# A change to a kernel

A Trainium2 kernel in raw Bass. Each change is traced through the code before it is run; then its result is given, and at the end why.

## The inputs

The reference program's inputs, by name, type and shape:

~~~text
x: float32 [8, 128, 256]
ctx_2048: float32 [8, 128, 256]
L0_xattn_ssm_kernel: float32 [16, 256]
L0_xattn_D: float32 [16]
L0_ffn_wq_gate: int32 [704, 256]
L0_ffn_s_gate: float32 [704]
L0_ffn_wq_up: int32 [704, 256]
L0_ffn_s_up: float32 [704]
L0_ffn_wq_down: int32 [256, 704]
L0_ffn_s_down: float32 [256]
~~~

## The kernel

This version passes the check below.

~~~python
from contextlib import ExitStack
import concourse.bass as bass
from concourse import mybir
F32 = mybir.dt.float32
F32R = mybir.dt.float32r
F16 = mybir.dt.float16
I32 = mybir.dt.int32
ALU = mybir.AluOpType
ACT = mybir.ActivationFunctionType
P = 128
B, H, C, L = 8, 16, 8, 256
HID = 704
ZERO_POINT = 128.0
EPS = 1e-5
HALVES = L // P
EXT = C + C // 2
PAIRS = C * (C // 2) + C // 2
COLS = B * PAIRS
TILE_HEADS = P // (B * C)
BLOCK_HEADS = 2 * TILE_HEADS
TILES = H // TILE_HEADS
BLOCKS = H // BLOCK_HEADS
ROWS = 2 * P
CHUNKS = -(-HID // P)
WARM_UP = 20
CHANNEL = B * TILE_HEADS
SPARE = 3 * CHANNEL
BACK = 4 * P + SPARE
CROSS = BACK + 3 * (P + SPARE)
TERMS = CROSS + P
SLOT_AT = [0, P, 2 * P, 3 * P, BACK, BACK + P + SPARE, BACK + 2 * (P + SPARE), CROSS]
def view(ap, offset, dims):
    return bass.AP(ap.tensor, ap.offset + offset, [list(ap.ap[0])] + [list(d) for d in dims])
def chunk_size(t):
    return min(P, HID - t * P)
def build(nc, x, ctx_ext, taps, skip, wg_t, s_gate, wu_t, s_up, wd_t, s_down, taps_pad, out):
    with ExitStack() as ctx:
        def sb(name, shape, dt=F32):
            return ctx.enter_context(nc.sbuf_tensor(name, shape, dt))
        def sem(name):
            return ctx.enter_context(nc.semaphore(name))
        x_sb = sb("x_sb", [P, TILES, L])
        k_ext = sb("k_ext", [P, H, HALVES, EXT * B])
        products = sb("products", [P, H, HALVES * COLS])
        windows = sb("windows", [P, BLOCK_HEADS, L])
        toeplitz = sb("toeplitz", [P, BLOCK_HEADS, L])
        taps_sb = sb("taps_sb", [H, P + L])
        skip_all = sb("skip_all", [P, H])
        anti = sb("anti", [P, P])
        skip_sb = sb("skip_sb", [H, 1])
        ident = sb("ident", [P, P])
        zeros = sb("zeros", [P, 2 * P], F16)
        q_rows = sb("q_rows", [P, 2, L])
        q_ext = sb("q_ext", [P, 2, TILE_HEADS * HALVES * EXT * B])
        terms = sb("terms", [P, 2, HALVES * TERMS])
        ident16 = sb("ident16", [P, P], F16)
        f_rows = sb("f_rows", [P, 2, L])
        f_row_parts = sb("f_row_parts", [P, 2, 2, L], F16)
        f_parts = sb("f_parts", [P, 2, HALVES, ROWS], F16)
        stats_q = sb("stats_q", [P, TILES, 6])
        moments_q = sb("moments_q", [P, TILES, 2])
        variance_q = sb("variance_q", [P, TILES])
        rstd_q = sb("rstd_q", [P, TILES])
        stats_f = sb("stats_f", [P, 2, 6])
        moments_f = sb("moments_f", [P, 2, 2])
        variance_f = sb("variance_f", [P, 2])
        rstd_f = sb("rstd_f", [P, 2])
        minus_half = sb("minus_half", [P, TILES])
        wg_int = sb("wg_int", [P, HALVES, HID], I32)
        wu_int = sb("wu_int", [P, HALVES, HID], I32)
        wd_int = sb("wd_int", [P, CHUNKS, L], I32)
        wg = sb("wg", [P, HALVES, HID], F16)
        wu = sb("wu", [P, HALVES, HID], F16)
        wd = sb("wd", [P, CHUNKS, L], F32R)
        sg_sb = sb("sg_sb", [P, CHUNKS])
        su_sb = sb("su_sb", [P, CHUNKS])
        sd_sb = sb("sd_sb", [P, L])
        gate_act = sb("gate_act", [P, CHUNKS, ROWS])
        hidden = sb("hidden", [P, CHUNKS, ROWS])
        h_hi = sb("h_hi", [P, CHUNKS, ROWS], F32R)
        h_lo = sb("h_lo", [P, CHUNKS, ROWS], F32R)
        ffn_out = sb("ffn_out", [P, 2, L])
        BANK = 512
        conv = [ctx.enter_context(nc.psum_tensor(f"conv{n}", [P, 2 * BANK], F32)) for n in range(2)]
        HALF0 = BANK - COLS
        turn = ctx.enter_context(nc.psum_tensor("turn", [P, BANK], F32))
        turn16 = turn[:, :].bitcast(F16).rearrange("p (n c l) -> p n c l", n=4, c=HALVES)[:, 0:2]
        gate_up = [ctx.enter_context(nc.psum_tensor(f"gate_up{n}", [P, 2, ROWS], F32)) for n in range(2)]
        down = ctx.enter_context(nc.psum_tensor("down", [P, 2, L], F32))
        taps_loaded = sem("taps_loaded")
        taps_ready = sem("taps_ready")
        taps_stored = sem("taps_stored")
        windows_loaded = [sem("window0_loaded"), sem("windows_loaded")]
        skip_loaded = sem("skip_loaded")
        windows_ready = sem("windows_ready")
        toeplitz_loaded = [sem(f"toeplitz_loaded{s}") for s in range(BLOCK_HEADS)]
        x0_loaded, x_loaded = sem("x0_loaded"), sem("x_loaded")
        k_loaded = [sem("k_head0_loaded"), sem("k_block0_loaded"), sem("k_block1_loaded"), sem("k_loaded")]
        w_loaded = [sem("wg_loaded"), sem("wu_loaded"), sem("wd_loaded")]
        w_ready = sem("w_ready")
        zeros_ready = sem("zeros_ready")
        ident_zeroed, ident_ready, anti_ready = sem("ident_zeroed"), sem("ident_ready"), sem("anti_ready")
        first_made = sem("first_made")
        made = sem("made")
        conv_done = sem("conv_done")
        half_ready = sem("half_ready")
        q_stats = sem("q_stats")
        q_moments = sem("q_moments")
        q_variance = sem("q_variance")
        q_rstd = sem("q_rstd")
        q_normed = sem("q_normed")
        q_turned = sem("q_turned")
        q_ready = sem("q_ready")
        terms_ready = sem("terms_ready")
        summed = sem("summed")
        x1_steps = sem("x1_steps")
        f_rstd = sem("f_rstd")
        f_steps = sem("f_steps")
        f_normed = sem("f_normed")
        f_turned = sem("f_turned")
        f_ready = sem("f_ready")
        gate_up_done = sem("gate_up_done")
        gate_act_ready = sem("gate_act_ready")
        hidden_ready = sem("hidden_ready")
        h_hi_ready = sem("h_hi_ready")
        h_lo_ready = sem("h_lo_ready")
        chunk_down = sem("chunk_down")
        waited = sem("waited")
        out_scaled = sem("out_scaled")
        out_ready = sem("out_ready")
        out_stored = sem("out_stored")
        credited = (chunk_down, hidden_ready, h_lo_ready, out_ready, out_scaled)
        def wait(eng, semaphore, per_block, block, offset):
            credit = 1 if semaphore in credited else 0
            if not isinstance(block, int) or per_block * block + offset > 0:
                eng.wait_ge(semaphore, block * per_block + (offset + credit))
        def wait_place(eng, semaphore, per_block, block, offset):
            wait(eng, semaphore, per_block, block, offset if isinstance(block, int) else max(offset, 0))
        def multiply_pairs(eng, n, done):
            k = k_ext[:, bass.ds(n, 1)]
            o = products[:, bass.ds(n, 1)]
            eng.tensor_tensor(
                view(o, 0, [[COLS, HALVES], [C * B, 4], [1, C * B]]),
                view(k, 0, [[EXT * B, HALVES], [0, 4], [1, C * B]]),
                view(k, 0, [[EXT * B, HALVES], [B, 4], [1, C * B]]), ALU.mult)
            eng.tensor_tensor(
                view(o, 4 * C * B, [[COLS, HALVES], [1, 4 * B]]),
                view(k, 0, [[EXT * B, HALVES], [1, 4 * B]]),
                view(k, 4 * B, [[EXT * B, HALVES], [1, 4 * B]]), ALU.mult).then_inc(done, 1)
        def subtract_high(eng, i, t):
            m = chunk_size(t)
            wait(eng, h_hi_ready, CHUNKS, i, t + 1)
            wait_place(eng, chunk_down, CHUNKS, i, t + 1 - CHUNKS)
            eng.tensor_tensor(h_lo[0:m, t, :], hidden[0:m, t, :], h_hi[0:m, t, :],
                              ALU.subtract).then_inc(h_lo_ready, 1)
        def add_ffn(eng, i, r):
            x1 = x_sb[:, bass.ds(i * 2 + r, 1), :]
            wait(eng, out_scaled, 2, i, r + 1)
            eng.tensor_tensor(x1, x1, ffn_out[:, r:r + 1, :], ALU.add).then_inc(out_ready, 1)
        def gate_up_of(i, t):
            if isinstance(i, int) and i == BLOCKS - 1 and t >= 2:
                n, half = divmod(t - 2, 2)
                return conv[n][:, half * BANK:(half + 1) * BANK].rearrange("p (n l) -> p n l", n=2)
            return gate_up[t % 2][:, :, :]
        block = ctx.enter_context(nc.Block())
        @block.sync
        def _(sp):
            def load_toeplitz(i, s):
                src = bass.AP(taps_pad.tensor, (i * BLOCK_HEADS + s) * (P + L) + 1, [[1, P], [1, L]])
                sp.dma_start(toeplitz[:, s, :], src).then_inc(toeplitz_loaded[s], 16)
            def store(i, r):
                wait(sp, out_ready, 2, i, r + 1)
                sp.dma_start(out_at(i, r), x_at(i, r)).then_inc(out_stored, 16)
            def out_at(i, r):
                return out[bass.ds((i * 2 + r) * P, P), :]
            def x_at(i, r):
                return x_sb[:, bass.ds(i * 2 + r, 1), :]
            sp.dma_start(k_ext[:, 0:1], ctx_ext[:, 0:1]).then_inc(k_loaded[0], 16)
            sp.dma_start(skip_all[:, :], skip.rearrange("h a -> (h a)").partition_broadcast(P)).then_inc(skip_loaded, 16)
            sp.dma_start(k_ext[:, 1:BLOCK_HEADS], ctx_ext[:, 1:BLOCK_HEADS]).then_inc(k_loaded[1], 16)
            sp.dma_start(windows[:, 1:, :],
                         bass.AP(taps.tensor, P + L + 1, [[1, P], [P + L, BLOCK_HEADS - 1], [1, L]]))\
                .then_inc(windows_loaded[1], 16)
            sp.dma_start(taps_sb[:, :], taps).then_inc(taps_loaded, 16)
            sp.dma_start(skip_sb[:, :], skip).then_inc(taps_loaded, 16)
            heads = slice(BLOCK_HEADS, 2 * BLOCK_HEADS)
            sp.dma_start(k_ext[:, heads], ctx_ext[:, heads]).then_inc(k_loaded[2], 16)
            sp.dma_start(x_sb[:, 2:TILES, :], x[ROWS:, :].rearrange("(t p) l -> p t l", p=P)).then_inc(x_loaded, 16)
            sp.wait_ge(taps_ready, 1)
            sp.dma_start(taps_pad, taps_sb[:, :]).then_inc(taps_stored, 16)
            sp.wait_ge(taps_stored, 16)
            for s in range(BLOCK_HEADS):
                load_toeplitz(1, s)
            sp.dma_start(wg_int[:, :, :], wg_t.rearrange("(c p) n -> p c n", p=P)).then_inc(w_loaded[0], 16)
            sp.dma_start(wu_int[:, :, :], wu_t.rearrange("(c p) n -> p c n", p=P)).then_inc(w_loaded[1], 16)
            heads = slice(2 * BLOCK_HEADS, H)
            sp.dma_start(k_ext[:, heads], ctx_ext[:, heads]).then_inc(k_loaded[3], 16)
            full = (CHUNKS - 1) * P
            sp.dma_start(wd_int[:, 0:CHUNKS - 1, :],
                         wd_t[0:full, :].rearrange("(t p) n -> p t n", p=P)).then_inc(w_loaded[2], 16)
            sp.dma_start(wd_int[0:HID - full, CHUNKS - 1, :], wd_t[full:HID, :]).then_inc(w_loaded[2], 16)
            sp.dma_start(sg_sb[:, :], s_gate).then_inc(w_loaded[2], 16)
            sp.dma_start(su_sb[:, :], s_up).then_inc(w_loaded[2], 16)
            sp.dma_start(sd_sb[:, :], s_down.partition_broadcast(P)).then_inc(w_loaded[2], 16)
            def reload(i):
                for s in range(BLOCK_HEADS):
                    wait(sp, conv_done, BLOCK_HEADS, i, s + 1)
                    load_toeplitz(i + 1, s)
            with sp.Fori(1, BLOCKS - 1) as i:
                reload(i)
                store(i - 1, 0)
                store(i - 1, 1)
            for i in range(BLOCKS - 2, BLOCKS):
                store(i, 0)
                store(i, 1)
            sp.wait_ge(out_stored, 16 * TILES)
        @block.gpsimd
        def _(pool):
            for semaphore in credited:
                pool.sem_inc(semaphore, 1)
            nc.gpsimd.memset(minus_half[:, :], -0.5).then_inc(half_ready, 1)
            nc.gpsimd.memset(ident[:, :], 0.0).then_inc(ident_zeroed, 1)
            nc.gpsimd.memset(anti[:, :], 0.0).then_inc(ident_zeroed, 1)
            pool.wait_ge(half_ready, 1)
            pool.wait_ge(ident_zeroed, 2)
            nc.gpsimd.affine_select(out=anti[:, :], in_=anti[:, :], compare_op=ALU.not_equal, fill=1.0,
                                    base=1 - P, pattern=[[1, P]], channel_multiplier=1).then_inc(anti_ready, 1)
            nc.gpsimd.affine_select(out=ident[:, :], in_=ident[:, :], compare_op=ALU.not_equal, fill=1.0,
                                    base=0, pattern=[[-1, P]], channel_multiplier=1).then_inc(ident_ready, 1)
            pool.wait_ge(ident_ready, 1)
            nc.gpsimd.tensor_copy(ident16[:, :], ident[:, :]).then_inc(ident_ready, 1)
            def root(base, power, result, done):
                nc.gpsimd.tensor_tensor(result, base, power, ALU.pow).then_inc(done, 1)
            def root_q(tiles, count):
                pool.wait_ge(q_variance, count)
                root(variance_q[:, tiles], minus_half[:, tiles], rstd_q[:, tiles], q_rstd)
            def root_f(i, r):
                wait(pool, x1_steps, 8, i, 4 * r + 4)
                wait(pool, f_normed, 2, i, r - 1)
                root(variance_f[:, r:r + 1], minus_half[:, 0:1], rstd_f[:, r:r + 1], f_rstd)
            def low_hidden(i, t):
                subtract_high(nc.gpsimd, i, t)
            def make(n):
                multiply_pairs(nc.gpsimd, n, made)
            def step(i):
                n = BLOCK_HEADS * i + BLOCK_HEADS
                low_hidden(i - 1, 0)
                make(n)
                low_hidden(i - 1, 1)
                make(n + 1)
                root_f(i, 0)
                low_hidden(i - 1, 2)
                low_hidden(i - 1, 3)
                root_f(i, 1)
                low_hidden(i - 1, 4)
                make(n + 2)
                low_hidden(i - 1, 5)
                make(n + 3)
                add_ffn(nc.gpsimd, i - 1, 0)
                add_ffn(nc.gpsimd, i - 1, 1)
            def last_step(i):
                low_hidden(i - 1, 0)
                root_f(i, 0)
                low_hidden(i - 1, 1)
                root_f(i, 1)
                for t in range(2, CHUNKS):
                    low_hidden(i - 1, t)
                add_ffn(nc.gpsimd, i - 1, 0)
                add_ffn(nc.gpsimd, i - 1, 1)
            root_q(slice(0, 2), 1)
            pool.wait_ge(k_loaded[1], 16)
            make(2)
            make(3)
            pool.wait_ge(k_loaded[2], 16)
            make(4)
            make(5)
            root_f(0, 0)
            root_q(slice(2, 4), 2)
            make(6)
            root_f(0, 1)
            root_q(slice(4, TILES), 3)
            make(7)
            pool.wait_ge(k_loaded[3], 16)
            with pool.Fori(1, BLOCKS - 1) as i:
                step(i)
            last_step(BLOCKS - 1)
        @block.scalar
        def _(act):
            def evict_q(i, r):
                wait(act, q_turned, 2, i, r + 1)
                wait(act, terms_ready, BLOCK_HEADS, i, 2 * r + 2 - BLOCK_HEADS)
                o, src = q_ext[:, r, :], turn[:, :]
                half, head = EXT * B, HALVES * EXT * B
                nc.scalar.activation(
                    view(o, 0, [[head, TILE_HEADS], [half, HALVES], [1, C * B]]),
                    view(src, 0, [[1, TILE_HEADS], [P, HALVES], [TILE_HEADS, C * B]]), ACT.Copy)
                nc.scalar.activation(
                    view(o, C * B, [[head, TILE_HEADS], [half, HALVES], [1, 4 * B]]),
                    view(src, 0, [[1, TILE_HEADS], [P, HALVES], [TILE_HEADS, 4 * B]]),
                    ACT.Copy).then_inc(q_ready, 1)
            def evict_f(i, r):
                wait(act, f_turned, 2, i, r + 1)
                nc.scalar.activation(f_parts[:, :, :, r * P:(r + 1) * P], turn16, ACT.Copy).then_inc(f_ready, 1)
            def gate(i, t):
                m = chunk_size(t)
                wait(act, gate_up_done, CHUNKS, i, t + 1)
                wait_place(act, hidden_ready, CHUNKS, i, t + 1 - CHUNKS)
                nc.scalar.activation(gate_act[0:m, t, :], gate_up_of(i, t)[0:m, 0, :], ACT.Silu,
                                     scale=sg_sb[0:m, t:t + 1]).then_inc(gate_act_ready, 1)
            def hidden_high(i, t):
                m = chunk_size(t)
                wait(act, hidden_ready, CHUNKS, i, t + 1)
                wait_place(act, chunk_down, CHUNKS, i, t + 1 - CHUNKS)
                nc.scalar.activation(h_hi[0:m, t, :], hidden[0:m, t, :], ACT.Copy).then_inc(h_hi_ready, 1)
            def convert(weights, integers):
                return nc.scalar.activation(weights, integers, ACT.Copy, bias=-ZERO_POINT)
            def convert_gate_up():
                act.wait_ge(w_loaded[0], 16)
                convert(wg[:, :, :], wg_int[:, :, :])
                act.wait_ge(w_loaded[1], 16)
                convert(wu[:, :, :], wu_int[:, :, :]).then_inc(w_ready, 1)
            def convert_down():
                act.wait_ge(w_loaded[2], 5 * 16)
                convert(wd[:, 0:CHUNKS - 1, :], wd_int[:, 0:CHUNKS - 1, :])
                m = chunk_size(CHUNKS - 1)
                convert(wd[0:m, CHUNKS - 1, :], wd_int[0:m, CHUNKS - 1, :]).then_inc(w_ready, 1)
            def step(i, current, following):
                if current:
                    evict_q(i, 1)
                for t in range(CHUNKS - 1):
                    gate(i - 1, t)
                    hidden_high(i - 1, t)
                gate(i - 1, CHUNKS - 1)
                if current:
                    evict_f(i, 0)
                hidden_high(i - 1, CHUNKS - 1)
                if current:
                    evict_f(i, 1)
                if following:
                    evict_q(i + 1, 0)
            def last_ffn(i):
                gate(i, 0)
                for t in range(1, CHUNKS):
                    gate(i, t)
                    hidden_high(i, t - 1)
                hidden_high(i, CHUNKS - 1)
            act.dma_start(windows[:, 0, :], bass.AP(taps.tensor, 1, [[1, P], [1, L]])).then_inc(windows_loaded[0], 16)
            act.dma_start(x_sb[:, 0:2, :], x[0:ROWS, :].rearrange("(t p) l -> p t l", p=P)).then_inc(x0_loaded, 16)
            nc.scalar.preload_act_table(ACT.Silu)
            evict_q(0, 0)
            evict_q(0, 1)
            convert_gate_up()
            evict_f(0, 0)
            evict_f(0, 1)
            evict_q(1, 0)
            convert_down()
            with act.Fori(1, BLOCKS - 1) as i:
                step(i, True, True)
            step(BLOCKS - 1, True, False)
            last_ffn(BLOCKS - 1)
        @block.vector
        def _(dve):
            dve.memset(zeros[:, :], 0.0).then_inc(zeros_ready, 1)
            def first_window(s):
                dve.scalar_tensor_tensor(out=windows[:, s, 0:P], in0=anti[:, :], scalar=skip_all[:, s:s + 1],
                                         in1=windows[:, s, 0:P], op0=ALU.mult, op1=ALU.add).then_inc(windows_ready, 1)
            def tile_of(i, r):
                return x_sb[:, bass.ds(i * 2 + r, 1), :].rearrange("p t l -> p (t l)")
            def variances_q(tiles, count):
                for t in tiles:
                    last = dve.bn_stats(stats_q[:, t, :], x_sb[:, t, :])
                last.then_inc(q_stats, 1)
                dve.wait_ge(q_stats, count)
                for t in tiles:
                    last = dve.bn_aggr(moments_q[:, t, :], stats_q[:, t, :])
                last.then_inc(q_moments, 1)
                dve.wait_ge(q_moments, count)
                dve.tensor_scalar(variance_q[:, tiles[0]:tiles[-1] + 1],
                                  view(moments_q[:, tiles[0], :], 1, [[2, len(tiles)]]), EPS, None,
                                  ALU.add).then_inc(q_variance, 1)
            def norm_q(i, r):
                tile = bass.ds(i * 2 + r, 1)
                wait(dve, q_turned, 2, i, r - 1)
                dve.tensor_scalar(q_rows[:, r, :], tile_of(i, r),
                                  moments_q[:, tile, 0:1].rearrange("p t c -> p (t c)"), rstd_q[:, tile],
                                  ALU.subtract, ALU.mult).then_inc(q_normed, 1)
            def wait_apart(semaphore, per_block, i, offset):
                wait(dve, semaphore, per_block, i, offset)
                dve.sem_inc(waited, 1)
            def add_attention(i, r):
                x1 = tile_of(i, r)
                wait(dve, summed, 2, i, r + 1)
                dve.tensor_tensor(x1, x1, turn[:, 0:L], ALU.add).then_inc(x1_steps, 1)
                wait_apart(x1_steps, 8, i, 4 * r + 1)
                dve.bn_stats(stats_f[:, r, :], x1).then_inc(x1_steps, 1)
                wait_apart(x1_steps, 8, i, 4 * r + 2)
                dve.bn_aggr(moments_f[:, r, :], stats_f[:, r, :]).then_inc(x1_steps, 1)
                wait(dve, x1_steps, 8, i, 4 * r + 3)
                dve.tensor_scalar(variance_f[:, r:r + 1], moments_f[:, r, 1:2], EPS, None,
                                  ALU.add).then_inc(x1_steps, 1)
            def norm_f(i, r):
                wait(dve, f_rstd, 2, i, r + 1)
                dve.tensor_scalar(f_rows[:, r, :], tile_of(i, r), moments_f[:, r, 0:1], rstd_f[:, r:r + 1],
                                  ALU.subtract, ALU.mult).then_inc(f_steps, 1)
                wait(dve, f_steps, 4, i, 2 * r + 1)
                wait(dve, f_turned, 2, i, r - 1)
                dve.tensor_copy(f_row_parts[:, r, 0, :], f_rows[:, r, :]).then_inc(f_steps, 1)
                wait(dve, f_steps, 4, i, 2 * r + 2)
                dve.tensor_tensor(f_row_parts[:, r, 1, :], f_rows[:, r, :], f_row_parts[:, r, 0, :],
                                  ALU.subtract).then_inc(f_normed, 1)
            def multiply_terms(i, s):
                r, h = s // TILE_HEADS, s % TILE_HEADS
                wait(dve, conv_done, BLOCK_HEADS, i, s + 1)
                if h == 0:
                    wait(dve, q_ready, 2, i, r + 1)
                    wait(dve, summed, 2, i, r - 1)
                y = conv[s % 2][:, :]
                q = q_ext[:, r, :]
                z = terms[:, r, :]
                half = EXT * B
                q0 = h * HALVES * half
                to = TILE_HEADS
                dve.tensor_tensor(view(z, h, [[TERMS, HALVES], [P, 4], [to, C * B]]),
                                  view(y, HALF0, [[COLS, HALVES], [C * B, 4], [1, C * B]]),
                                  view(q, q0, [[half, HALVES], [B, 4], [1, C * B]]), ALU.mult)
                dve.tensor_tensor(view(z, h + BACK + CHANNEL,
                                       [[TERMS, HALVES], [P + SPARE + CHANNEL, 3], [to, C * B]]),
                                  view(y, HALF0 + C * B, [[COLS, HALVES], [C * B, 3], [1, C * B]]),
                                  view(q, q0, [[half, HALVES], [0, 3], [1, C * B]]), ALU.mult)
                dve.tensor_tensor(view(z, h + BACK - 2 * CHANNEL,
                                       [[TERMS, HALVES], [P + SPARE + CHANNEL, 3], [to, 3 * B]]),
                                  view(y, HALF0 + (C + 5) * B, [[COLS, HALVES], [C * B, 3], [1, 3 * B]]),
                                  view(q, q0 + 5 * B, [[half, HALVES], [0, 3], [1, 3 * B]]), ALU.mult)
                dve.tensor_tensor(view(z, h + CROSS, [[TERMS, HALVES], [4 * CHANNEL, 2], [to, 4 * B]]),
                                  view(y, HALF0 + 4 * C * B, [[COLS, HALVES], [0, 2], [1, 4 * B]]),
                                  view(q, q0 + 4 * B, [[half, HALVES], [4 * B, 2], [1, 4 * B]]),
                                  ALU.mult).then_inc(terms_ready, 1)
            def hidden_units(i, t):
                m = chunk_size(t)
                wait(dve, gate_act_ready, CHUNKS, i, t + 1)
                wait_place(dve, h_lo_ready, CHUNKS, i, t + 1 - CHUNKS)
                dve.scalar_tensor_tensor(out=hidden[0:m, t, :], in0=gate_up_of(i, t)[0:m, 1, :],
                                         scalar=su_sb[0:m, t:t + 1], in1=gate_act[0:m, t, :],
                                         op0=ALU.mult, op1=ALU.mult).then_inc(hidden_ready, 1)
            def scale_out(i):
                wait(dve, chunk_down, CHUNKS, i, CHUNKS)
                for r in range(2):
                    wait_place(dve, out_ready, 2, i, r - 1)
                    dve.tensor_tensor(ffn_out[:, r, :], down[:, r, :], sd_sb[:, :],
                                      ALU.mult).then_inc(out_scaled, 1)
            def first_step():
                multiply_terms(0, 2)
                add_attention(0, 0)
                multiply_terms(0, 3)
                dve.wait_ge(x_loaded, 16)
                variances_q(range(2, 4), 2)
                dve.wait_ge(q_rstd, 2)
                norm_q(1, 0)
                norm_f(0, 0)
                add_attention(0, 1)
                norm_q(1, 1)
                norm_f(0, 1)
                variances_q(range(4, TILES), 3)
                multiply_terms(1, 0)
                multiply_terms(1, 1)
                dve.wait_ge(q_rstd, 3)
            def step(i):
                hidden_units(i - 1, 0)
                multiply_terms(i, 2)
                hidden_units(i - 1, 1)
                multiply_terms(i, 3)
                hidden_units(i - 1, 2)
                add_attention(i, 0)
                hidden_units(i - 1, 3)
                norm_q(i + 1, 0)
                norm_f(i, 0)
                add_attention(i, 1)
                hidden_units(i - 1, 4)
                norm_q(i + 1, 1)
                norm_f(i, 1)
                hidden_units(i - 1, 5)
                multiply_terms(i + 1, 0)
                scale_out(i - 1)
                multiply_terms(i + 1, 1)
            def last_step(i):
                multiply_terms(i, 2)
                hidden_units(i - 1, 0)
                multiply_terms(i, 3)
                add_attention(i, 0)
                hidden_units(i - 1, 1)
                norm_f(i, 0)
                add_attention(i, 1)
                hidden_units(i - 1, 2)
                norm_f(i, 1)
                for t in range(3, CHUNKS):
                    hidden_units(i - 1, t)
                scale_out(i - 1)
            def last_ffn(i):
                hidden_units(i, 0)
                for t in range(1, CHUNKS):
                    hidden_units(i, t)
                    subtract_high(dve, i, t - 1)
                subtract_high(dve, i, CHUNKS - 1)
                scale_out(i)
                for r in range(2):
                    add_ffn(dve, i, r)
            dve.wait_ge(k_loaded[0], 16)
            multiply_pairs(dve, 0, first_made)
            dve.wait_ge(windows_loaded[0], 16)
            dve.wait_ge(skip_loaded, 16)
            dve.wait_ge(anti_ready, 1)
            first_window(0)
            dve.wait_ge(x0_loaded, 16)
            variances_q(range(0, 2), 1)
            dve.wait_ge(k_loaded[1], 16)
            multiply_pairs(dve, 1, first_made)
            dve.wait_ge(windows_loaded[1], 16)
            first_window(1)
            dve.wait_ge(q_rstd, 1)
            norm_q(0, 0)
            norm_q(0, 1)
            first_window(2)
            first_window(3)
            dve.wait_ge(taps_loaded, 32)
            dve.tensor_tensor(taps_sb[:, P:P + 1], taps_sb[:, P:P + 1], skip_sb[:, :], ALU.add).then_inc(taps_ready, 1)
            multiply_terms(0, 0)
            multiply_terms(0, 1)
            first_step()
            with dve.Fori(1, BLOCKS - 1) as i:
                step(i)
            last_step(BLOCKS - 1)
            last_ffn(BLOCKS - 1)
        @block.tensor
        def _(pe):
            def turn_q(i, r):
                wait(pe, q_normed, 2, i, r + 1)
                if r == 0:
                    wait(pe, f_ready, 2, i, 0)
                else:
                    wait(pe, q_ready, 2, i, 1)
                for c in range(HALVES):
                    last = nc.tensor.transpose(turn[:, c * P:(c + 1) * P], q_rows[:, r, c * P:(c + 1) * P],
                                               ident[:, :])
                last.then_inc(q_turned, 1)
            def turn_f(i, r):
                wait(pe, f_normed, 2, i, r + 1)
                if r == 0:
                    wait(pe, x1_steps, 8, i, 5)
                else:
                    wait(pe, f_ready, 2, i, 1)
                for part in range(2):
                    for c in range(HALVES):
                        last = nc.tensor.transpose(turn16[:, part, c, :],
                                                   f_row_parts[:, r, part, c * P:(c + 1) * P], ident16[:, :])
                last.then_inc(f_turned, 1)
            def convolve(i, s):
                if isinstance(i, int) and i == 0:
                    if s < 2:
                        pe.wait_ge(first_made, s + 1)
                    else:
                        pe.wait_ge(made, s - 1)
                    pe.wait_ge(windows_ready, s + 1)
                else:
                    wait(pe, made, BLOCK_HEADS, i, s - 1)
                    wait(pe, toeplitz_loaded[s], 16, i, 0)
                wait(pe, terms_ready, BLOCK_HEADS, i, s - 1)
                y = conv[s % 2]
                halves = [products[:, bass.ds(i * BLOCK_HEADS + s, 1), c * COLS:(c + 1) * COLS]
                          .rearrange("p h n -> p (h n)") for c in range(HALVES)]
                matrix = windows if isinstance(i, int) and i == 0 else toeplitz
                within, across = matrix[:, s, 0:P], matrix[:, s, P:L]
                nc.tensor.matmul(y[:, HALF0:BANK], within, halves[0], start=True, stop=True)
                nc.tensor.matmul(y[:, BANK:BANK + COLS], within, halves[1], start=True, stop=False)
                nc.tensor.matmul(y[:, BANK:BANK + COLS], across, halves[0], start=False,
                                 stop=True).then_inc(conv_done, 1)
            def sum_terms(i, r):
                wait(pe, terms_ready, BLOCK_HEADS, i, 2 * r + 2)
                if r == 0:
                    wait(pe, q_ready, 2, i, 2)
                else:
                    wait(pe, x1_steps, 8, i, 1)
                z = terms[:, r, :]
                for c in range(HALVES):
                    for slot in range(C):
                        cols = view(z, c * TERMS + SLOT_AT[slot], [[1, P]])
                        last = nc.tensor.matmul(turn[:, c * P:(c + 1) * P], cols, ident[:, :],
                                                is_transpose=True, start=(slot == 0), stop=(slot == C - 1))
                last.then_inc(summed, 1)
            def gates(i, t):
                m = chunk_size(t)
                if t == 0:
                    wait(pe, f_ready, 2, i, 2)
                if not (isinstance(i, int) and i == BLOCKS - 1 and t >= 2):
                    wait_place(pe, hidden_ready, CHUNKS, i, t - 1)
                for n, w in enumerate((wg, wu)):
                    for c in range(HALVES):
                        for part in range(2):
                            last = nc.tensor.matmul(gate_up_of(i, t)[0:m, n, :], w[:, c, t * P:t * P + m],
                                                    f_parts[:, part, c, :], start=(c == 0 and part == 0),
                                                    stop=(c == HALVES - 1 and part == 1))
                last.then_inc(gate_up_done, 1)
            def downs(i, t):
                m = chunk_size(t)
                wait(pe, h_lo_ready, CHUNKS, i, t + 1)
                if t == 0:
                    pe.wait_ge(w_ready, 2)
                    wait_place(pe, out_scaled, 2, i, 0)
                for r in range(2):
                    for part in (h_hi, h_lo):
                        last = nc.tensor.matmul(down[:, r, :], part[0:m, t, r * P:(r + 1) * P], wd[0:m, t, :],
                                                start=(t == 0 and r == 0 and part is h_hi),
                                                stop=(t == CHUNKS - 1 and part is h_lo), skip_group_check=True)
                last.then_inc(chunk_down, 1)
            def warm_up():
                pe.wait_ge(zeros_ready, 1)
                for n in range(WARM_UP):
                    nc.tensor.matmul(turn[:, 0:2 * P], zeros[:, 0:P], zeros[:, :], start=True, stop=True)
            def first_step():
                convolve(0, 0)
                pe.wait_ge(ident_ready, 2)
                turn_q(0, 0)
                convolve(0, 1)
                turn_q(0, 1)
                convolve(0, 2)
                sum_terms(0, 0)
                convolve(0, 3)
                convolve(1, 0)
                sum_terms(0, 1)
                convolve(1, 1)
                turn_f(0, 0)
                turn_f(0, 1)
                turn_q(1, 0)
            def step(i):
                turn_q(i, 1)
                gates(i - 1, 0)
                convolve(i, 2)
                gates(i - 1, 1)
                convolve(i, 3)
                gates(i - 1, 2)
                downs(i - 1, 0)
                sum_terms(i, 0)
                gates(i - 1, 3)
                downs(i - 1, 1)
                sum_terms(i, 1)
                gates(i - 1, 4)
                downs(i - 1, 2)
                gates(i - 1, 5)
                turn_f(i, 0)
                convolve(i + 1, 0)
                turn_f(i, 1)
                downs(i - 1, 3)
                downs(i - 1, 4)
                turn_q(i + 1, 0)
                convolve(i + 1, 1)
                downs(i - 1, 5)
            def last_step(i):
                turn_q(i, 1)
                convolve(i, 2)
                gates(i - 1, 0)
                convolve(i, 3)
                sum_terms(i, 0)
                gates(i - 1, 1)
                sum_terms(i, 1)
                gates(i - 1, 2)
                downs(i - 1, 0)
                gates(i - 1, 3)
                downs(i - 1, 1)
                gates(i - 1, 4)
                downs(i - 1, 2)
                gates(i - 1, 5)
                turn_f(i, 0)
                downs(i - 1, 3)
                turn_f(i, 1)
                downs(i - 1, 4)
                downs(i - 1, 5)
            def last_ffn(i):
                for t in range(CHUNKS):
                    gates(i, t)
                for t in range(CHUNKS):
                    downs(i, t)
            warm_up()
            first_step()
            pe.wait_ge(w_ready, 1)
            with pe.Fori(1, BLOCKS - 1) as i:
                step(i)
            last_step(BLOCKS - 1)
            last_ffn(BLOCKS - 1)
def kernel(x, ctx_2048, L0_xattn_ssm_kernel, L0_xattn_D, L0_ffn_wq_gate, L0_ffn_s_gate, L0_ffn_wq_up,
           L0_ffn_s_up, L0_ffn_wq_down, L0_ffn_s_down):
    import numpy as np
    import concourse.bacc as bacc
    from concourse.bass_utils import run_bass_kernel_spmd
    rows = np.asarray(x).reshape(B, TILES, TILE_HEADS, C, L).transpose(1, 3, 0, 2, 4).reshape(TILES * P, L)
    k = np.asarray(ctx_2048).reshape(B, H, C, HALVES, P)[..., ::-1].transpose(4, 1, 3, 2, 0)
    k = np.concatenate([k, k[:, :, :, :4]], axis=3).reshape(P, H, HALVES, EXT * B)
    taps = np.zeros((H, P + L), np.asarray(L0_xattn_ssm_kernel).dtype)
    taps[:, P:] = np.asarray(L0_xattn_ssm_kernel)
    def columns(s):
        padded = np.zeros(CHUNKS * P, np.asarray(s).dtype)
        padded[:HID] = np.asarray(s)
        return padded.reshape(CHUNKS, P).T
    arrays = {
        "x": rows,
        "ctx_ext": k,
        "taps": taps,
        "skip": np.asarray(L0_xattn_D).reshape(H, 1),
        "wg_t": np.asarray(L0_ffn_wq_gate).T,
        "s_gate": columns(L0_ffn_s_gate),
        "wu_t": np.asarray(L0_ffn_wq_up).T,
        "s_up": columns(L0_ffn_s_up),
        "wd_t": np.asarray(L0_ffn_wq_down).T,
        "s_down": np.asarray(L0_ffn_s_down),
    }
    arrays = {name: np.ascontiguousarray(a) for name, a in arrays.items()}
    nc = bacc.Bacc("TRN2", target_bir_lowering=False, num_devices=1)
    args = [nc.dram_tensor(name, a.shape, mybir.dt.from_np(a.dtype), kind="ExternalInput").ap()
            for name, a in arrays.items()]
    taps_pad = nc.dram_tensor("taps_pad", (H, P + L), F32).ap()
    out = nc.dram_tensor("out", (H * B * C, L), F32, kind="ExternalOutput").ap()
    build(nc, *args, taps_pad, out)
    got = run_bass_kernel_spmd(nc, [arrays], core_ids=[0]).results[0]["out"]
    return np.asarray(got).reshape(TILES, C, B, TILE_HEADS, L).transpose(2, 0, 3, 1, 4).reshape(B, H * C, L)
~~~

## The check

Each version is built for the chip and then run in the instruction-level simulator with its race detector on. The run must end, and the outputs must be finite and agree with the reference within bounds. A version can fail by a data race, a semaphore race, a deadlock, NaN or inf, wrong values, a read of memory that it has not written, or a refusal by the build. The simulator fills memory that was never written with NaN and refuses most reads of bytes that still belong to an earlier tile.

## Change 1, to the kernel above

~~~diff
--- before.py
+++ after.py
@@ -22,7 +22,7 @@
 BLOCKS = H // BLOCK_HEADS
 ROWS = 2 * P
 CHUNKS = -(-HID // P)
-WARM_UP = 20
+WARM_UP = 16
 CHANNEL = B * TILE_HEADS
 SPARE = 3 * CHANNEL
 BACK = 4 * P + SPARE
@@ -57,6 +57,7 @@
         f_rows = sb("f_rows", [P, 2, L])
         f_row_parts = sb("f_row_parts", [P, 2, 2, L], F16)
         f_parts = sb("f_parts", [P, 2, HALVES, ROWS], F16)
+        last_f_parts = sb("last_f_parts", [P, 2, HALVES, ROWS], F16)
         stats_q = sb("stats_q", [P, TILES, 6])
         moments_q = sb("moments_q", [P, TILES, 2])
         variance_q = sb("variance_q", [P, TILES])
@@ -157,11 +158,15 @@
             x1 = x_sb[:, bass.ds(i * 2 + r, 1), :]
             wait(eng, out_scaled, 2, i, r + 1)
             eng.tensor_tensor(x1, x1, ffn_out[:, r:r + 1, :], ALU.add).then_inc(out_ready, 1)
+        def is_last(i):
+            return isinstance(i, int) and i == BLOCKS - 1
         def gate_up_of(i, t):
-            if isinstance(i, int) and i == BLOCKS - 1 and t >= 2:
-                n, half = divmod(t - 2, 2)
+            if is_last(i) and t < 4:
+                n, half = divmod(t, 2)
                 return conv[n][:, half * BANK:(half + 1) * BANK].rearrange("p (n l) -> p n l", n=2)
             return gate_up[t % 2][:, :, :]
+        def f_parts_of(i):
+            return last_f_parts if is_last(i) else f_parts
         block = ctx.enter_context(nc.Block())
         @block.sync
         def _(sp):
@@ -274,8 +279,8 @@
             pool.wait_ge(k_loaded[2], 16)
             make(4)
             make(5)
+            root_q(slice(2, 4), 2)
             root_f(0, 0)
-            root_q(slice(2, 4), 2)
             make(6)
             root_f(0, 1)
             root_q(slice(4, TILES), 3)
@@ -300,7 +305,7 @@
                     ACT.Copy).then_inc(q_ready, 1)
             def evict_f(i, r):
                 wait(act, f_turned, 2, i, r + 1)
-                nc.scalar.activation(f_parts[:, :, :, r * P:(r + 1) * P], turn16, ACT.Copy).then_inc(f_ready, 1)
+                nc.scalar.activation(f_parts_of(i)[:, :, :, r * P:(r + 1) * P], turn16, ACT.Copy).then_inc(f_ready, 1)
             def gate(i, t):
                 m = chunk_size(t)
                 wait(act, gate_up_done, CHUNKS, i, t + 1)
@@ -324,39 +329,44 @@
                 convert(wd[:, 0:CHUNKS - 1, :], wd_int[:, 0:CHUNKS - 1, :])
                 m = chunk_size(CHUNKS - 1)
                 convert(wd[0:m, CHUNKS - 1, :], wd_int[0:m, CHUNKS - 1, :]).then_inc(w_ready, 1)
-            def step(i, current, following):
-                if current:
-                    evict_q(i, 1)
+            def step(i):
+                evict_q(i, 1)
                 for t in range(CHUNKS - 1):
                     gate(i - 1, t)
                     hidden_high(i - 1, t)
                 gate(i - 1, CHUNKS - 1)
-                if current:
-                    evict_f(i, 0)
+                evict_f(i, 0)
                 hidden_high(i - 1, CHUNKS - 1)
-                if current:
-                    evict_f(i, 1)
-                if following:
-                    evict_q(i + 1, 0)
+                evict_f(i, 1)
+                evict_q(i + 1, 0)
+            def last_step(i):
+                evict_q(i, 1)
+                for t in range(CHUNKS):
+                    gate(i - 1, t)
+                    if t == CHUNKS - 1:
+                        evict_f(i, 1)
+                    hidden_high(i - 1, t)
+                    if t == 3:
+                        evict_f(i, 0)
             def last_ffn(i):
                 gate(i, 0)
                 for t in range(1, CHUNKS):
                     gate(i, t)
                     hidden_high(i, t - 1)
                 hidden_high(i, CHUNKS - 1)
+            act.dma_start(x_sb[:, 0:2, :], x[0:ROWS, :].rearrange("(t p) l -> p t l", p=P)).then_inc(x0_loaded, 16)
             act.dma_start(windows[:, 0, :], bass.AP(taps.tensor, 1, [[1, P], [1, L]])).then_inc(windows_loaded[0], 16)
-            act.dma_start(x_sb[:, 0:2, :], x[0:ROWS, :].rearrange("(t p) l -> p t l", p=P)).then_inc(x0_loaded, 16)
             nc.scalar.preload_act_table(ACT.Silu)
             evict_q(0, 0)
             evict_q(0, 1)
             convert_gate_up()
+            evict_q(1, 0)
             evict_f(0, 0)
             evict_f(0, 1)
-            evict_q(1, 0)
             convert_down()
             with act.Fori(1, BLOCKS - 1) as i:
-                step(i, True, True)
-            step(BLOCKS - 1, True, False)
+                step(i)
+            last_step(BLOCKS - 1)
             last_ffn(BLOCKS - 1)
         @block.vector
         def _(dve):
@@ -387,27 +397,49 @@
             def wait_apart(semaphore, per_block, i, offset):
                 wait(dve, semaphore, per_block, i, offset)
                 dve.sem_inc(waited, 1)
-            def add_attention(i, r):
+            def add_sum(i, r):
                 x1 = tile_of(i, r)
                 wait(dve, summed, 2, i, r + 1)
                 dve.tensor_tensor(x1, x1, turn[:, 0:L], ALU.add).then_inc(x1_steps, 1)
+            def row_stats(i, r):
                 wait_apart(x1_steps, 8, i, 4 * r + 1)
-                dve.bn_stats(stats_f[:, r, :], x1).then_inc(x1_steps, 1)
+                dve.bn_stats(stats_f[:, r, :], tile_of(i, r)).then_inc(x1_steps, 1)
+            def row_moments(i, r):
                 wait_apart(x1_steps, 8, i, 4 * r + 2)
                 dve.bn_aggr(moments_f[:, r, :], stats_f[:, r, :]).then_inc(x1_steps, 1)
+            def row_variance(i, r):
                 wait(dve, x1_steps, 8, i, 4 * r + 3)
                 dve.tensor_scalar(variance_f[:, r:r + 1], moments_f[:, r, 1:2], EPS, None,
                                   ALU.add).then_inc(x1_steps, 1)
-            def norm_f(i, r):
+            def norm_rows(i, r):
                 wait(dve, f_rstd, 2, i, r + 1)
                 dve.tensor_scalar(f_rows[:, r, :], tile_of(i, r), moments_f[:, r, 0:1], rstd_f[:, r:r + 1],
                                   ALU.subtract, ALU.mult).then_inc(f_steps, 1)
+            def high_rows(i, r):
                 wait(dve, f_steps, 4, i, 2 * r + 1)
                 wait(dve, f_turned, 2, i, r - 1)
                 dve.tensor_copy(f_row_parts[:, r, 0, :], f_rows[:, r, :]).then_inc(f_steps, 1)
+            def low_rows(i, r):
                 wait(dve, f_steps, 4, i, 2 * r + 2)
                 dve.tensor_tensor(f_row_parts[:, r, 1, :], f_rows[:, r, :], f_row_parts[:, r, 0, :],
                                   ALU.subtract).then_inc(f_normed, 1)
+            def add_attention(i, r):
+                add_sum(i, r)
+                row_stats(i, r)
+                row_moments(i, r)
+                row_variance(i, r)
+            def norm_f(i, r):
+                norm_rows(i, r)
+                high_rows(i, r)
+                low_rows(i, r)
+            def norm_f_and_add_attention(i):
+                norm_rows(i, 0)
+                add_sum(i, 1)
+                high_rows(i, 0)
+                row_stats(i, 1)
+                low_rows(i, 0)
+                row_moments(i, 1)
+                row_variance(i, 1)
             def multiply_terms(i, s):
                 r, h = s // TILE_HEADS, s % TILE_HEADS
                 wait(dve, conv_done, BLOCK_HEADS, i, s + 1)
@@ -449,19 +481,18 @@
                     dve.tensor_tensor(ffn_out[:, r, :], down[:, r, :], sd_sb[:, :],
                                       ALU.mult).then_inc(out_scaled, 1)
             def first_step():
+                dve.wait_ge(x_loaded, 16)
+                variances_q(range(2, 4), 2)
                 multiply_terms(0, 2)
                 add_attention(0, 0)
                 multiply_terms(0, 3)
-                dve.wait_ge(x_loaded, 16)
-                variances_q(range(2, 4), 2)
                 dve.wait_ge(q_rstd, 2)
                 norm_q(1, 0)
-                norm_f(0, 0)
-                add_attention(0, 1)
                 norm_q(1, 1)
+                norm_f_and_add_attention(0)
                 norm_f(0, 1)
+                multiply_terms(1, 0)
                 variances_q(range(4, TILES), 3)
-                multiply_terms(1, 0)
                 multiply_terms(1, 1)
                 dve.wait_ge(q_rstd, 3)
             def step(i):
@@ -473,8 +504,7 @@
                 add_attention(i, 0)
                 hidden_units(i - 1, 3)
                 norm_q(i + 1, 0)
-                norm_f(i, 0)
-                add_attention(i, 1)
+                norm_f_and_add_attention(i)
                 hidden_units(i - 1, 4)
                 norm_q(i + 1, 1)
                 norm_f(i, 1)
@@ -483,35 +513,35 @@
                 scale_out(i - 1)
                 multiply_terms(i + 1, 1)
             def last_step(i):
+                hidden_units(i - 1, 0)
                 multiply_terms(i, 2)
-                hidden_units(i - 1, 0)
                 multiply_terms(i, 3)
                 add_attention(i, 0)
                 hidden_units(i - 1, 1)
-                norm_f(i, 0)
-                add_attention(i, 1)
+                norm_f_and_add_attention(i)
                 hidden_units(i - 1, 2)
                 norm_f(i, 1)
                 for t in range(3, CHUNKS):
                     hidden_units(i - 1, t)
-                scale_out(i - 1)
             def last_ffn(i):
                 hidden_units(i, 0)
                 for t in range(1, CHUNKS):
                     hidden_units(i, t)
                     subtract_high(dve, i, t - 1)
+                    if t == 1:
+                        scale_out(i - 1)
                 subtract_high(dve, i, CHUNKS - 1)
                 scale_out(i)
                 for r in range(2):
                     add_ffn(dve, i, r)
             dve.wait_ge(k_loaded[0], 16)
             multiply_pairs(dve, 0, first_made)
+            dve.wait_ge(x0_loaded, 16)
+            variances_q(range(0, 2), 1)
             dve.wait_ge(windows_loaded[0], 16)
             dve.wait_ge(skip_loaded, 16)
             dve.wait_ge(anti_ready, 1)
             first_window(0)
-            dve.wait_ge(x0_loaded, 16)
-            variances_q(range(0, 2), 1)
             dve.wait_ge(k_loaded[1], 16)
             multiply_pairs(dve, 1, first_made)
             dve.wait_ge(windows_loaded[1], 16)
@@ -534,9 +564,11 @@
         def _(pe):
             def turn_q(i, r):
                 wait(pe, q_normed, 2, i, r + 1)
-                if r == 0:
+                if isinstance(i, int) and i == 1 and r == 0:
+                    pe.wait_ge(x1_steps, 5)
+                else:
                     wait(pe, f_ready, 2, i, 0)
-                else:
+                if r == 1:
                     wait(pe, q_ready, 2, i, 1)
                 for c in range(HALVES):
                     last = nc.tensor.transpose(turn[:, c * P:(c + 1) * P], q_rows[:, r, c * P:(c + 1) * P],
@@ -544,7 +576,9 @@
                 last.then_inc(q_turned, 1)
             def turn_f(i, r):
                 wait(pe, f_normed, 2, i, r + 1)
-                if r == 0:
+                if isinstance(i, int) and i == 0 and r == 0:
+                    pe.wait_ge(q_ready, 3)
+                elif r == 0:
                     wait(pe, x1_steps, 8, i, 5)
                 else:
                     wait(pe, f_ready, 2, i, 1)
@@ -590,13 +624,15 @@
                 m = chunk_size(t)
                 if t == 0:
                     wait(pe, f_ready, 2, i, 2)
-                if not (isinstance(i, int) and i == BLOCKS - 1 and t >= 2):
+                if not is_last(i):
                     wait_place(pe, hidden_ready, CHUNKS, i, t - 1)
+                elif t >= 4:
+                    wait(pe, hidden_ready, CHUNKS, i, t + 1 - CHUNKS)
                 for n, w in enumerate((wg, wu)):
                     for c in range(HALVES):
                         for part in range(2):
                             last = nc.tensor.matmul(gate_up_of(i, t)[0:m, n, :], w[:, c, t * P:t * P + m],
-                                                    f_parts[:, part, c, :], start=(c == 0 and part == 0),
+                                                    f_parts_of(i)[:, part, c, :], start=(c == 0 and part == 0),
                                                     stop=(c == HALVES - 1 and part == 1))
                 last.then_inc(gate_up_done, 1)
             def downs(i, t):
@@ -627,9 +663,9 @@
                 convolve(1, 0)
                 sum_terms(0, 1)
                 convolve(1, 1)
+                turn_q(1, 0)
                 turn_f(0, 0)
                 turn_f(0, 1)
-                turn_q(1, 0)
             def step(i):
                 turn_q(i, 1)
                 gates(i - 1, 0)
@@ -655,8 +691,8 @@
                 downs(i - 1, 5)
             def last_step(i):
                 turn_q(i, 1)
+                gates(i - 1, 0)
                 convolve(i, 2)
-                gates(i - 1, 0)
                 convolve(i, 3)
                 sum_terms(i, 0)
                 gates(i - 1, 1)
@@ -665,16 +701,18 @@
                 downs(i - 1, 0)
                 gates(i - 1, 3)
                 downs(i - 1, 1)
+                turn_f(i, 0)
                 gates(i - 1, 4)
                 downs(i - 1, 2)
                 gates(i - 1, 5)
-                turn_f(i, 0)
+                turn_f(i, 1)
                 downs(i - 1, 3)
-                turn_f(i, 1)
+                gates(i, 0)
                 downs(i - 1, 4)
+                gates(i, 1)
                 downs(i - 1, 5)
             def last_ffn(i):
-                for t in range(CHUNKS):
+                for t in range(2, CHUNKS):
                     gates(i, t)
                 for t in range(CHUNKS):
                     downs(i, t)
~~~

### Trace

1. Hunks in order.
- `WARM_UP` 20→16: matmul count into `turn`.
- New `last_f_parts` (2 KiB per partition), `is_last`, `f_parts_of`. `gate_up_of` now puts chunks 0..3 of the last block in `conv[0]`/`conv[1]`, and 4 and 5 in `gate_up[0]`/`[1]`.
- Pool: `root_q(slice(2, 4), 2)` before `root_f(0, 0)`.
- Scalar: `evict_f` writes `f_parts_of(i)`; new `last_step`; the two DMAs are swapped; `evict_q(1, 0)` before `evict_f(0, *)`.
- Vector: `add_attention`/`norm_f` split and interleaved; first step reordered; `scale_out(i - 1)` moved from `last_step` into `last_ffn`.
- Tensor: waits of `turn_q`, `turn_f` and `gates` altered; `turn_q(1, 0)` before `turn_f(0, *)`; `turn_f(3, *)`, `gates(3, 0)` and `gates(3, 1)` moved into the last step.

2. Constants: TILE_HEADS=2, BLOCK_HEADS=4, TILES=8, BLOCKS=4, CHUNKS=6; the loops run i=1,2 and the peeled block is 3. Space: the large buffers plus the small ones come to roughly 155 KiB per partition with the new 2 KiB, well under the limit. PSUM stays at 4+1+2+1 = 8 banks. The shorter warm-up writes zeros that no later instruction reads, so it closes.

3. Does `turn` keep one owner at a time in the first step? The new order ends `sum_terms(0,1)`, `turn_q(1,0)`, `turn_f(0,0)`, `turn_f(0,1)`, `turn_q(1,1)`.
- `turn_q(1,0)` has `pe.wait_ge(x1_steps, 5)`; the fifth increment is `add_sum(0,1)`, which reads `turn`. The first four come from `add_attention(0,0)`, finished before it through `f_rstd`.
- `turn_f(0,0)` waits `q_ready` 3, that is `evict_q(1,0)`. `turn_f(0,1)` waits `f_ready` 1. `turn_q(1,1)` takes the else branch, `f_ready` 2, and `q_ready` 3.
- Scalar runs `evict_q(1,0)`, `evict_f(0,0)`, `evict_f(0,1)`, the same order. Closed.

4. Does the first step stall?
- Vector waits `x_loaded` after incrementing `taps_ready`; that DMA is issued before `sp.wait_ge(taps_ready, 1)`.
- `dve.wait_ge(q_rstd, 2)` needs Pool's `root_q(2:4)`, now ahead of `root_f(0,0)` and dependent only on `q_variance` 2 and `make(2)`..`make(5)`.
- `norm_q(1,0)` needs `q_turned` 1, `norm_q(1,1)` needs 2; both precede.
- `add_sum(0,1)` needs `summed` 2: `convolve(1,0)` needs `made` 3 (n=4) and `terms_ready` 3, both available.
- `multiply_terms(1,0)` needs `conv_done` 5 and `q_ready` 3; `turn_q(1,0)` needs `q_normed` 3 and `x1_steps` 5, issued earlier on Vector. `evict_q(1,0)` needs `terms_ready` 2. No cycle.

5. Interleaved norm: `norm_rows(i,0)` raises `f_steps` to 4i+1, `high_rows(i,0)` waits that and raises to 4i+2, `low_rows` waits 4i+2. `row_stats(i,1)` waits `x1_steps` 8i+5, `row_moments` 8i+6, `row_variance` 8i+7. For i=0, 1 and 3 the counts match their producers, so every same-engine read has a wait. In the loop `add_sum(i,1)` needs `sum_terms(i,1)`, behind `gates(i-1,3)` (hidden 0 and 1) and `downs(i-1,1)`, already supplied. Closed.

6. Last block's operands. `evict_f(3,0)` and `evict_f(3,1)` get an integer 3, so they write `last_f_parts`; `gates(3,0)` waits `f_ready` 8 and reads that name. Block 2's `f_parts` is not overwritten while `gates(2,4)` and `gates(2,5)` remain.
- `gates(3,0..3)` overwrite the conv banks with no `hidden_ready` wait. `sum_terms(3,1)`, earlier on the same queue, waited `terms_ready` 16, so every Vector read of both conv tensors is finished.
- `gates(3,4)` waits `hidden_ready` 18+4+1-6=17, chunk (2,4), the previous user of `gate_up[0]`; t=5 waits 18. Banks close.

7. Does the last step deadlock? `turn_f(3,0)` needs `f_normed` 7, which Vector reaches after `hidden_units(2,1)`. Scalar's `evict_f(3,0)` follows `hidden_high(2,3)`, needing `hidden_units(2,3)`, which follows `norm_f(3,1)` and needs Pool's `root_f(3,1)` only. `gates(2,5)` needs chunk (2,3). `turn_f(3,1)` needs `f_ready` 7. `downs(3,0)` needs `out_scaled` 6, given by the moved `scale_out(2)`, whose `chunk_down` 18 needs `downs(2,5)`, issued before. Pool's `add_ffn(2,*)` follows all its `low_hidden`. No cycle.

8. What did the moved `scale_out(i - 1)` order? It waits `chunk_down` 18, so Vector formerly entered `last_ffn` only after `downs(2,5)`, hence after all Pool `low_hidden(2,*)`. `h_lo_ready` has two incrementing engines: Pool for blocks 0..2 and Vector in `subtract_high(dve, 3, t)`. Credit aside, Pool's (2,5) is increment 18 and Vector's (3,0) is increment 19.

The new Vector order is `hidden_units(3,0)`, `hidden_units(3,1)`, `subtract_high(dve,3,0)`, and only then `scale_out(2)`.

9. Is Pool's increment 18 ordered before Vector's first one by some other path? Each wait on that path:
- `hidden_units(3,0)` and `(3,1)`: `h_lo_ready` 13 and 14.
- `gate_act_ready` 20: Scalar's `gate(3,1)`, needing `gate_up_done` 20 and `hidden_ready` 14.
- `gates(3,1)` on Tensor stands after `downs(2,4)`, which waited `h_lo_ready` 17. `downs(2,5)`, waiting 18, stands after `gates(3,1)`.
- `subtract_high(dve,3,0)`: `h_hi_ready` 19 and `chunk_down` 13. Scalar's `hidden_high(2,5)` precedes h_hi 19, but that only permits Pool's subtraction; it does not show it done.
So the path proves 17 and not 18. With Pool late in `low_hidden(2,5)`, Vector's increment lifts the count to 18 and `downs(2,5)` passes without `h_lo[0:64, 5, :]` of block 2. The Trainium skill's overview states that the engines run in parallel and synchronise only through semaphores, so no queue order joins Pool and Vector.

10. Do other shared counters suffer? `out_ready` is raised by Pool for block 2 and by Vector for block 3, but `scale_out(3)` waits `out_ready` 6 before `add_ffn(dve,3,0)`. `hidden_units(3,2..4)` wait for `h_lo_ready` 15..17 after the moved `scale_out(2)`, so chunks 2..4 are ordered. The gap opens in the t=1 trip.

11. Forecast. The arithmetic, banks and new buffer hold, and no cycle appears. The fault is the wait in `downs(2,5)`, which either Pool's (2,5) or Vector's (3,0) increment of `h_lo_ready` can meet. On the likely schedule Pool arrives first and values would be right, so wrong values are less likely than a report from the race detector. The stale read of `h_lo` would be a data race too, but its cause is the ambiguous wait, so a semaphore race is ranked first.

Verdict before the run: it fails with a semaphore race (chance of passing: 14 in 100).

### Result

The version failed with a semaphore race.

~~~text
SemaphoreRace: DVE (I-1043) increments semaphore 148:h_lo_ready from 19 to 20 and is not ordered after PE (I-1649)'s wait for it >= 19, which can be met by Pool (I-444) (incremented it to 19) and also by this update: on hardware the wait may pass after either.
~~~

## Trying a fix

Step 9 found it. With the credit, PE's `h_lo_ready` wait for 19 is `downs(2,5)`; Pool's update to 19 is `low_hidden(2,5)`; DVE's from 19 to 20 is `subtract_high(dve, 3, 0)`. The repair must order that DVE update after PE's wait, as `scale_out(2)` can.

~~~diff
--- before.py
+++ after.py
@@ -528,7 +528,7 @@
                 for t in range(1, CHUNKS):
                     hidden_units(i, t)
-                    subtract_high(dve, i, t - 1)
                     if t == 1:
                         scale_out(i - 1)
+                    subtract_high(dve, i, t - 1)
                 subtract_high(dve, i, CHUNKS - 1)
                 scale_out(i)
~~~

`scale_out(2)` waits for `chunk_down` 18 before credit, raised by `downs(2,5)` after its wait, so every Vector update of `h_lo_ready` comes later. The risk is a cycle: `downs(2,5)` needs `gates(3,0)`, `gates(3,1)` and Pool's last subtraction, whose Vector inputs all precede the moved call. `scale_out(2)` still stands after `hidden_units(3,1)`, as intended, and no count changes. A second fault hidden in the reordered first or last step remains possible but looks unlikely. Chance of passing: 88 in 100.

The patched version passed the check.

The pass confirms the moved wait and shows that the other hunks run with it in the simulator; no run tested any hunk alone, and the patched version was not run on a chip. The patch cures the fault. It gives up placing `subtract_high(dve, 3, 0)` ahead of `scale_out(2)` and its waits. A narrower repair, not run, is a Vector wait for 18 on `h_lo_ready`, credit aside, just before that subtraction. The try's sentence that the repair must order the update after PE's wait is therefore too strict: ordering it after Pool's increment to 19, with the earlier increments that the wait counts, is enough.

## Why change 1 failed

This rule decides the case: where one increment meets a wait for at least a count and another engine's could also meet it, that other increment must be ordered after the wait, or after the increments that the wait counted.

Before the change, `scale_out(i - 1)` at the end of Vector's `last_step` gave that order through its wait on `chunk_down`.

A chip could be harmed too: `downs(2,5)` could read block 1's `h_lo[0:64, 5, :]`. This stale read was not run.

The trace in hindsight. Steps 8 and 9 decided it, and they hold.

Step 1 is false in saying that `turn_f(3, *)` moved into the last step: both calls were already in Tensor's `last_step` and only moved earlier inside it. Step 4 is false in "dependent only on `q_variance` 2 and `make(2)`..`make(5)`": Pool also passes `root_q(slice(0, 2), 1)`, `k_loaded[1]` and `k_loaded[2]` first. Step 7 is false in "needs Pool's `root_f(3,1)` only": `hidden_units(2,3)` also waits `gate_act_ready` 16, and `high_rows(3,1)` waits `f_steps` 15 and `f_turned` 6. Neither closes a cycle.

The patched version's pass settles, in the simulator, the first-step order, the conv-bank reuse, the deadlock doubts and the shared `out_ready`. Step 11's likely schedule, with Pool first, was a guess that the message's order bears out.

To carry over. When a call containing a wait is moved later, check which increments that wait held back, above all where two engines increment one counting semaphore: for each wait that an increment of the second engine could help to meet though the wait does not count it, that increment must be ordered after the increments that the wait counts, as `scale_out(3)` does for `out_ready`, or after the wait itself.
